# A change to a kernel

A Trainium2 kernel in Tile. Each change is traced through the code before it is run; then its result is given, and at the end why.

## The inputs

From the reference program:

~~~python
kernel_name = 'mk_prb_d1_jaxref_r8_2b400a'
_drawn_inputs = setup_inputs
def setup_inputs(seed: int=0):
    np.random.seed(seed)
    _w = jnp.asarray
    def _L0_attn_setup():
        import jax, jax.numpy as jnp
        import numpy as np
        B, S, D, H, F = (4, 1024, 128, 16, 64)
        DK = D // H
        EPS = 1e-06
        def _heads(x, W, b):
            y = jnp.einsum('bsd,de->bse', x, W) + b
            return y.reshape(x.shape[0], x.shape[1], H, DK).transpose(0, 2, 1, 3)
        key = jax.random.key(seed)
        ks = jax.random.split(key, 6)
        scale = 1.0 / np.sqrt(D)
        x = jax.random.normal(ks[0], (B, S, D), dtype=jnp.float32)
        Wq = jax.random.normal(ks[1], (D, D), dtype=jnp.float32) * scale
        Wk = jax.random.normal(ks[2], (D, D), dtype=jnp.float32) * scale
        Wv = jax.random.normal(ks[3], (D, D), dtype=jnp.float32) * scale
        Wo = jax.random.normal(ks[4], (D, D), dtype=jnp.float32) * scale
        rw = jax.random.normal(ks[5], (H, DK, F), dtype=jnp.float32) / np.sqrt(DK)
        zb = jnp.zeros((D,), dtype=jnp.float32)
        return {'x': x, 'Wq': Wq, 'bq': zb, 'Wk': Wk, 'bk': zb, 'Wv': Wv, 'bv': zb, 'Wo': Wo, 'bo': zb, 'rw': rw}
    _L0_attn_in = _L0_attn_setup()
    def _L0_ffn_setup():
        import jax, jax.numpy as jnp
        import numpy as np
        E, H, I = (8, 128, 512)
        B, S = (4, 256)
        key = jax.random.key(seed)
        k0, k1, k2, k3 = jax.random.split(key, 4)
        s = 0.02
        return {'hidden_states': jax.random.normal(k0, (B, S, H), dtype=jnp.float32), 'w1': jax.random.normal(k1, (E, H, I), dtype=jnp.float32) * s, 'b1': jnp.zeros((E, I), dtype=jnp.float32), 'w2': jax.random.normal(k2, (E, I, H), dtype=jnp.float32) * s, 'b2': jnp.zeros((E, H), dtype=jnp.float32), 'wr': jax.random.normal(k3, (H, E), dtype=jnp.float32) * s, 'br': jnp.zeros((E,), dtype=jnp.float32)}
    _L0_ffn_in = _L0_ffn_setup()
    _d = {'L0_attn_x': _L0_attn_in['x'], 'L0_attn_Wq': _L0_attn_in['Wq'], 'L0_attn_bq': _L0_attn_in['bq'], 'L0_attn_Wk': _L0_attn_in['Wk'], 'L0_attn_bk': _L0_attn_in['bk'], 'L0_attn_Wv': _L0_attn_in['Wv'], 'L0_attn_bv': _L0_attn_in['bv'], 'L0_attn_Wo': _L0_attn_in['Wo'], 'L0_attn_bo': _L0_attn_in['bo'], 'L0_attn_rw': _L0_attn_in['rw'], 'L0_ffn_w1': _L0_ffn_in['w1'], 'L0_ffn_b1': _L0_ffn_in['b1'], 'L0_ffn_w2': _L0_ffn_in['w2'], 'L0_ffn_b2': _L0_ffn_in['b2'], 'L0_ffn_wr': _L0_ffn_in['wr'], 'L0_ffn_br': _L0_ffn_in['br']}
    _x0 = _d['L0_attn_x']
    _d['L0_attn_x'] = jax.random.normal(jax.random.fold_in(jax.random.key(seed), 1), (16, 256, 128), dtype=_x0.dtype)
    del _x0
    return _d
def setup_inputs(seed=0):
    import zlib
    import numpy as np
    out = dict(_drawn_inputs(seed))
    spreads = {'L0_attn_bq': (0.0, 0.8),
     'L0_attn_bk': (0.0, 0.8),
     'L0_attn_bv': (0.0, 0.1),
     'L0_attn_bo': (0.0, 0.1),
     'L0_ffn_b1': (0.0, 0.636),
     'L0_ffn_b2': (0.0, 0.1),
     'L0_ffn_br': (0.0, 0.1)}
    factors = {}
    for name, (base, spread) in spreads.items():
        noise = np.random.default_rng([zlib.crc32(name.encode()), seed]).standard_normal(out[name].shape)
        drawn = base * np.exp(spread * noise) if base else spread * noise
        out[name] = jnp.asarray(drawn.astype(out[name].dtype))
    for name, factor in factors.items():
        out[name] = (out[name] * factor).astype(out[name].dtype)
    return out
~~~

## The kernel

This version passes the check below.

~~~python
from contextlib import ExitStack
import concourse.bass as bass
import concourse.tile as tile
from concourse import mybir
from concourse._compat import with_exitstack
from concourse.masks import make_identity, make_upper_triangular
F32 = mybir.dt.float32
I32 = mybir.dt.int32
AF = mybir.ActivationFunctionType
ALU = mybir.AluOpType
AX = mybir.AxisListType
PSUM = bass.MemoryType.PSUM
DRAM = bass.MemoryType.DRAM
P = 128
B, S, D = 16, 256, 128
NTOK = B * S
NT = NTOK // P
H, DK, F = 16, 8, 64
HF = H * F
NPAIR = H // 2
Q = 32
KW = P + 1
E, I = 8, 512
NC = I // P
NSLOT = NT + E - 1
W1O, W2O, B1O, B2O = 0, I, 2 * I, 2 * I + NC
WROW = B2O + D
EPS = 1e-6
LN_EPS = 1e-5
CHUNK_B = 4
NCHUNK = B // CHUNK_B
CT = 2 * CHUNK_B
NONE = NTOK
AHEAD = 3
FFN_FROM, FFN_TO = 4, 15
_COLS = {}
_n = 0
for _k, _w in [
    ("wv", D), ("wr", E), ("bv", D), ("br", E), ("bo", D),
    ("wq", D), ("wk", D), ("bq", 1), ("bk", 1), ("rwf", 2 * P), ("wo", D),
]:
    _COLS[_k] = (_n, _n + _w)
    _n += _w
CW = _n
CW0 = _COLS["bo"][1]
@with_exitstack
def attn_plus_top1_moe(ctx: ExitStack, tc: tile.TileContext, x, cpack, wpack, out):
    nc = tc.nc
    const = ctx.enter_context(tc.tile_pool(name="const", bufs=1))
    route = ctx.enter_context(tc.tile_pool(name="route", bufs=1))
    wpool = ctx.enter_context(tc.tile_pool(name="wpool", bufs=AHEAD + 2))
    xpool = ctx.enter_context(tc.tile_pool(name="xpool", bufs=AHEAD + 2))
    norm = ctx.enter_context(tc.tile_pool(name="norm", bufs=4))
    xnp = ctx.enter_context(tc.tile_pool(name="xnp", bufs=2))
    work = ctx.enter_context(tc.tile_pool(name="work", bufs=2))
    work3 = ctx.enter_context(tc.tile_pool(name="work3", bufs=3))
    dram = ctx.enter_context(tc.tile_pool(name="dram", bufs=1, space=DRAM))
    ps_f = ctx.enter_context(tc.tile_pool(name="ps_f", bufs=4, space=PSUM))
    ps_sm = ctx.enter_context(tc.tile_pool(name="ps_sm", bufs=3, space=PSUM))
    ps_h = ctx.enter_context(tc.tile_pool(name="ps_h", bufs=1, space=PSUM))
    x_v = x.rearrange("b (p j) d -> p b j d", j=2)
    out_v = out.rearrange("b (p j) d -> p b j d", j=2)
    xc = []
    for c in range(NCHUNK):
        t = const.tile([P, CHUNK_B, 2, D], F32, name=f"x_{c}")
        step = 2 if c == 0 else CHUNK_B
        for i in range(0, CHUNK_B, step):
            b0 = c * CHUNK_B + i
            nc.sync.dma_start(out=t[:, i : i + step], in_=x_v[:, b0 : b0 + step])
        xc.append(t)
    cw0 = const.tile([P, CW0], F32, name="cw0")
    nc.scalar.dma_start(out=cw0, in_=cpack[:, :CW0])
    cw1 = const.tile([P, CW - CW0], F32, name="cw1")
    nc.scalar.dma_start(out=cw1, in_=cpack[:, CW0:])
    def cst(k):
        a, z = _COLS[k]
        return cw0[:, a:z] if z <= CW0 else cw1[:, a - CW0 : z - CW0]
    wvr = cw0[:, : D + E]
    bv_bc, br_bc, bo_bc = cst("bv"), cst("br"), cst("bo")
    ident = const.tile([P, P], F32, name="ident")
    make_identity(nc, ident)
    tri = const.tile([P, P], F32, name="tri")
    make_upper_triangular(nc, tri, val=1.0, diag=True)
    ones = const.tile([P, P], F32, name="ones")
    nc.gpsimd.memset(ones, 1.0)
    zeros = const.tile([1, P], F32, name="zeros")
    nc.vector.memset(zeros, 0.0)
    iota_i = const.tile([P, P], I32, name="iota_i")
    nc.gpsimd.iota(iota_i, pattern=[[1, P]], base=0, channel_multiplier=0)
    iota_f = const.tile([P, P], F32, name="iota_f")
    nc.vector.tensor_copy(iota_f, iota_i)
    pid_i = const.tile([P, 1], I32, name="pid_i")
    nc.gpsimd.iota(pid_i, pattern=[[1, 1]], base=0, channel_multiplier=1)
    pid_f = const.tile([P, 1], F32, name="pid_f")
    nc.vector.tensor_copy(pid_f, pid_i)
    tok_i = const.tile([P, NT], I32, name="tok_i")
    nc.gpsimd.iota(tok_i, pattern=[[S, B], [1, 2]], base=-NONE, channel_multiplier=2)
    tok_f = const.tile([P, NT], F32, name="tok_f")
    nc.vector.tensor_copy(tok_f, tok_i)
    slot_i = const.tile([P, NSLOT], I32, name="slot_i")
    nc.gpsimd.iota(slot_i, pattern=[[P, NSLOT]], base=0, channel_multiplier=1)
    slot_f = const.tile([P, NSLOT], F32, name="slot_f")
    nc.vector.tensor_copy(slot_f, slot_i)
    hid_i = const.tile([P, 1], I32, name="hid_i")
    nc.vector.tensor_scalar(hid_i, pid_i, 3, 1, ALU.logical_shift_right, ALU.bitwise_and)
    hid_f = const.tile([P, 1], F32, name="hid_f")
    nc.vector.tensor_copy(hid_f, hid_i)
    hmask = const.tile([P, P], F32, name="hmask")
    nc.vector.tensor_scalar(hmask[:, :F], hid_f.to_broadcast([P, F]), 0.0, None, ALU.is_equal)
    nc.vector.tensor_scalar(hmask[:, F:], hid_f.to_broadcast([P, F]), 1.0, None, ALU.is_equal)
    xd = dram.tile([NTOK + 1, D], F32, name="xd")
    yd = dram.tile([NTOK + NSLOT * P, D], F32, name="yd")
    xd_v = xd[:NTOK].rearrange("(b p j) d -> p b j d", p=P, j=2)
    yd_v = yd[:NTOK].rearrange("(b p j) d -> p b j d", p=P, j=2)
    kps = []
    for i in range(2):
        t = const.tile([P, 2, NPAIR, KW], F32, name=f"kp_{i}")
        nc.gpsimd.memset(t[:, :, :, P:], EPS)
        kps.append(t)
    xnT, vaug = [], []
    lg = route.tile([P, NT, E], F32, name="lg")
    nc.sync.dma_start(out=xd[NTOK:], in_=zeros)
    def layernorm(c):
        xf = xc[c].rearrange("p b j d -> p (b j) d")
        st = norm.tile([P, CHUNK_B, 6], F32, name="st")
        for i in range(CHUNK_B):
            nc.vector.bn_stats(st[:, i, :], xc[c][:, i].rearrange("p j d -> p d j"))
        st3 = st.rearrange("p b (j s) -> p (b j) s", s=3)
        var = norm.tile([P, CT], F32, name="var")
        nc.vector.tensor_scalar(var, st3[:, :, 2], 1.0 / D, LN_EPS, ALU.mult, ALU.add)
        sd = norm.tile([P, CT], F32, name="sd")
        nc.scalar.activation(sd, var, AF.Sqrt)
        rs = norm.tile([P, CT], F32, name="rs")
        nc.vector.reciprocal(rs, sd)
        nc.vector.tensor_mul(rs, rs, var)
        nc.vector.tensor_add(sd, sd, rs)
        nc.vector.tensor_scalar_mul(sd, sd, 0.5)
        rstd = norm.tile([P, CT], F32, name="rstd")
        nc.vector.reciprocal(rstd, sd)
        nmr = norm.tile([P, CT], F32, name="nmr")
        nc.vector.scalar_tensor_tensor(nmr, st3[:, :, 1], -1.0, rstd, ALU.mult, ALU.mult)
        xn_c = xnp.tile([P, CT, D], F32, tag="xn", name="xn")
        xnT_c = xnp.tile([P, CT, P], F32, tag="xnT", name="xnT", bufs=3)
        va_c = const.tile([P, CT, NPAIR, Q], F32, name=f"va_{c}")
        nc.gpsimd.memset(va_c[:, :, :, Q // 2 :], 1.0)
        for i in range(CT):
            nc.scalar.activation(
                xn_c[:, i, :], xf[:, i, :], AF.Identity, bias=nmr[:, i : i + 1], scale=rstd[:, i : i + 1]
            )
        nc.sync.dma_start(
            out=xd_v[:, c * CHUNK_B : (c + 1) * CHUNK_B], in_=xn_c.rearrange("p (b j) d -> p b j d", j=2)
        )
        for g in range(CT // 4):
            pt = ps_sm.tile([P, 4, P], F32, tag="sm", name="pt")
            for i in range(4):
                nc.tensor.transpose(pt[:, i, :], xn_c[:, 4 * g + i, :], ident)
            nc.scalar.copy(xnT_c[:, 4 * g : 4 * g + 4, :], pt)
        for g in range(CT // 2):
            pv = ps_f.tile([P, 2, D + E], F32, tag="f", name="pv")
            for i in range(2):
                nc.tensor.matmul(pv[:, i, :], xnT_c[:, 2 * g + i, :], wvr, start=True, stop=True)
            i0 = c * CT + 2 * g
            nc.vector.tensor_add(
                lg[:, i0 : i0 + 2, :], pv[:, :, D:], br_bc.unsqueeze(1).to_broadcast([P, 2, E])
            )
            nc.vector.tensor_add(
                va_c[:, 2 * g : 2 * g + 2, :, : Q // 2],
                pv[:, :, :D].rearrange("p t (h d) -> p t h d", d=Q // 2),
                bv_bc.rearrange("p (h d) -> p h d", d=Q // 2).unsqueeze(1).to_broadcast([P, 2, NPAIR, Q // 2]),
            )
        xnT.append(xnT_c)
        vaug.append(va_c)
    rt = {}
    def routing():
        def bc_e(a):
            return a.unsqueeze(2).to_broadcast([P, NT, E])
        m1 = route.tile([P, NT], F32, name="m1")
        nc.vector.tensor_reduce(m1, lg, AX.X, ALU.max)
        oh = route.tile([P, NT, E], F32, name="oh")
        nc.vector.tensor_tensor(oh, lg, bc_e(m1), ALU.is_equal)
        rank = route.tile([P, E], F32, name="rank")
        nc.vector.tensor_scalar(rank, iota_f[:, :E], -1.0, float(E), ALU.mult, ALU.add)
        nc.vector.tensor_mul(oh, oh, rank.unsqueeze(1).to_broadcast([P, NT, E]))
        first = route.tile([P, NT], F32, name="first")
        nc.vector.tensor_reduce(first, oh, AX.X, ALU.max)
        nc.vector.tensor_tensor(oh, oh, bc_e(first), ALU.is_equal)
        ohf = oh.rearrange("p t e -> p (t e)")
        pref_ps = ps_sm.tile([P, NT, E], F32, tag="sm", name="pref_ps")
        nc.tensor.matmul(pref_ps.rearrange("p t e -> p (t e)"), tri, ohf, start=True, stop=True)
        tot_ps = ps_sm.tile([P, NT, E], F32, tag="sm", name="tot_ps")
        nc.tensor.matmul(tot_ps.rearrange("p t e -> p (t e)"), ones, ohf, start=True, stop=True)
        tot = route.tile([P, E, NT], F32, name="tot")
        nc.vector.tensor_copy(tot, tot_ps.rearrange("p t e -> p e t"))
        one_et = route.tile([P, E * NT], F32, name="one_et")
        nc.vector.memset(one_et, 1.0)
        run = route.tile([P, E, NT], F32, name="run")
        nc.vector.tensor_tensor_scan(
            run.rearrange("p e t -> p (e t)"), one_et, tot.rearrange("p e t -> p (e t)"), 0.0, ALU.mult, ALU.add
        )
        cnt = route.tile([P, E], F32, name="cnt")
        nc.vector.tensor_reduce(cnt, tot, AX.X, ALU.add)
        gt = route.tile([P, E, NT], F32, name="gt")
        edge = route.tile([P, NT], F32, name="edge")
        nc.vector.tensor_scalar_mul(edge, iota_f[:, :NT], float(P))
        nc.vector.tensor_tensor(
            gt,
            cnt.unsqueeze(2).to_broadcast([P, E, NT]),
            edge.unsqueeze(1).to_broadcast([P, E, NT]),
            ALU.is_gt,
        )
        ntile = route.tile([P, E], F32, name="ntile")
        nc.vector.tensor_reduce(ntile, gt, AX.X, ALU.add)
        cum = route.tile([P, E], F32, name="cum")
        nc.vector.tensor_tensor_scan(cum, one_et[:, :E], ntile, 0.0, ALU.mult, ALU.add)
        off = route.tile([P, E], F32, name="off")
        nc.vector.tensor_sub(off, cum, ntile)
        nc.vector.tensor_scalar(off, off, float(P), -1.0, ALU.mult, ALU.add)
        nc.vector.tensor_sub(off, off, run[:, :, NT - 1])
        nc.vector.tensor_add(off, off, cnt)
        nc.vector.tensor_sub(run, run, tot)
        nc.vector.tensor_add(run, run, off.unsqueeze(2).to_broadcast([P, E, NT]))
        slot = route.tile([P, NT, E], F32, name="slot")
        nc.vector.tensor_add(slot, pref_ps, run.rearrange("p e t -> p t e"))
        nc.vector.tensor_mul(slot, slot, oh)
        dest_f = route.tile([P, NT], F32, name="dest_f")
        nc.vector.tensor_reduce(dest_f, slot, AX.X, ALU.add)
        dest = route.tile([P, NT], I32, name="dest")
        nc.vector.tensor_copy(dest, dest_f)
        lo_i = route.tile([P, NT], I32, name="lo_i")
        nc.vector.tensor_scalar(lo_i, dest, P - 1, None, ALU.bitwise_and)
        hi_i = route.tile([P, NT], I32, name="hi_i")
        nc.vector.tensor_scalar(hi_i, dest, 7, None, ALU.logical_shift_right)
        lo_f = route.tile([P, NT], F32, name="lo_f")
        nc.vector.tensor_copy(lo_f, lo_i)
        hi_f = route.tile([P, NT], F32, name="hi_f")
        nc.vector.tensor_copy(hi_f, hi_i)
        high = route.tile([P, NT, NSLOT], F32, name="high")
        nc.vector.tensor_tensor(
            high,
            iota_f[:, :NSLOT].unsqueeze(1).to_broadcast([P, NT, NSLOT]),
            hi_f.unsqueeze(2).to_broadcast([P, NT, NSLOT]),
            ALU.is_equal,
        )
        nc.vector.tensor_mul(high, high, tok_f.unsqueeze(2).to_broadcast([P, NT, NSLOT]))
        ps_tok = ps_sm.tile([P, NSLOT], F32, tag="sm", name="ps_tok")
        for g in range(NT // CT):
            tiles = slice(g * CT, (g + 1) * CT)
            low = xnp.tile([P, CT, P], F32, tag="xn", name="low")
            nc.vector.tensor_tensor(
                low,
                iota_f.unsqueeze(1).to_broadcast([P, CT, P]),
                lo_f[:, tiles].unsqueeze(2).to_broadcast([P, CT, P]),
                ALU.is_equal,
            )
            for i in range(g * CT, (g + 1) * CT):
                nc.tensor.matmul(ps_tok, low[:, i % CT, :], high[:, i, :], start=(i == 0), stop=(i == NT - 1))
        token = route.tile([P, NSLOT], I32, name="token")
        routed = nc.vector.tensor_scalar_add(token, ps_tok, float(NONE))
        spare = route.tile([P, NSLOT], F32, name="spare")
        nc.vector.scalar_tensor_tensor(spare, ps_tok, 0.0, slot_f, ALU.is_equal, ALU.mult)
        row = route.tile([P, NSLOT], I32, name="row")
        nc.vector.scalar_tensor_tensor(row, spare, float(NONE), ps_tok, ALU.add, ALU.add)
        le = route.tile([1, NSLOT, E], F32, name="le")
        nc.vector.tensor_tensor(
            le,
            cum[:1].unsqueeze(1).to_broadcast([1, NSLOT, E]),
            iota_f[:1, :NSLOT].unsqueeze(2).to_broadcast([1, NSLOT, E]),
            ALU.is_le,
        )
        exp_f = route.tile([1, NSLOT], F32, name="exp_f")
        nc.vector.tensor_reduce(exp_f, le, AX.X, ALU.add)
        expert = route.tile([1, NSLOT], I32, name="expert")
        nc.vector.tensor_scalar_min(expert, exp_f, float(E - 1))
        lg2 = route.tile([P, NT, E], F32, name="lg2")
        nc.vector.scalar_tensor_tensor(lg2, oh, -3.0e38, lg, ALU.mult, ALU.add)
        gate = route.tile([P, NT], F32, name="gate")
        nc.vector.tensor_reduce(gate, lg2, AX.X, ALU.max)
        nc.vector.tensor_sub(gate, gate, m1)
        nc.scalar.activation(gate, gate, AF.Exp)
        nc.vector.tensor_scalar_add(gate, gate, 1.0)
        nc.vector.reciprocal(gate, gate)
        rt.update(token=token, row=row, expert=expert, gate=gate, routed=routed)
    def after(ins, earlier, why, kind=mybir.DependencyClass.Sync):
        tc.add_manual_dep(
            ins.ins,
            earlier.ins.name,
            mybir.DependencyInfo(kind, mybir.DependencyReason.DATA),
            reason=why,
        )
    proj, feats = {}, {}
    def project(k):
        c, i0 = 4 * k // CT, 4 * k % CT
        rhs = xnT[c][:, i0 : i0 + 4, :].rearrange("p t k -> p (t k)")
        res = []
        for w, bias, name in (("wk", "bk", "kT"), ("wq", "bq", "qT")):
            pp = ps_sm.tile([P, 512], F32, tag="sm", name="pp")
            nc.tensor.matmul(pp, cst(w), rhs, start=True, stop=True)
            t = work.tile([P, 4, P], F32, name=name)
            nc.scalar.activation(t.rearrange("p t k -> p (t k)"), pp, AF.Identity, bias=cst(bias))
            res.append(t)
        proj[k] = res
    def key_features(b):
        kT = proj[b // 2][0]
        kp = kps[b % 2]
        pk = [ps_f.tile([P, 2, 2 * P], F32, tag="f", name="pk") for _ in range(4)]
        for t in range(2):
            for g in range(4):
                rows = slice(Q * g, Q * g + Q)
                nc.tensor.matmul(
                    pk[g][:, t, :], kT[rows, 2 * (b % 2) + t, :], cst("rwf")[rows], start=True, stop=True
                )
        for g in range(4):
            nc.scalar.activation(
                kp[:, :, 2 * g : 2 * g + 2, :P], pk[g].rearrange("p t (j f) -> p t j f", f=P), AF.Relu
            )
    def query_features(k, i):
        qT = proj[k][1].rearrange("p t k -> p (t k)")
        if i == 0:
            feats[k] = work.tile([P, NPAIR, 4 * P], F32, name="qpT")
        pq = [ps_f.tile([P, 512], F32, tag="f", name="pq") for _ in range(4)]
        for u in range(2):
            cols = slice(u * S, (u + 1) * S)
            for g in range(4):
                rows = slice(Q * g, Q * g + Q)
                nc.tensor.matmul(
                    pq[g][:, cols],
                    cst("rwf")[rows, i * P : (i + 1) * P],
                    qT[rows, cols],
                    start=True,
                    stop=True,
                )
        for g in range(4):
            nc.vector.tensor_scalar(feats[k][:, 2 * g + i, :], pq[g], 0.0, EPS, ALU.max, ALU.add)
    state = {}
    def keys_values(b):
        c, bl = b // CHUNK_B, b % CHUNK_B
        kp = kps[b % 2]
        pkv = ps_sm.tile([P, 2, KW], F32, tag="sm", name="pkv")
        for r in range(2):
            for t in range(2):
                for q in range(4):
                    j = 4 * r + q
                    nc.tensor.matmul(
                        pkv[Q * q : Q * q + Q, r, :],
                        vaug[c][:, 2 * bl + t, j, :],
                        kp[:, t, j, :],
                        start=(t == 0),
                        stop=(t == 1),
                    )
        kvm = work.tile([P, 2, P], F32, name="kvm")
        for r in range(2):
            nc.vector.scalar_tensor_tensor(
                kvm[:, r, :], pkv[:, r, :P], pkv[:, r, P:], hmask, ALU.add, ALU.mult
            )
        state[b] = kvm
    def transpose_kv(b):
        kvm = state[b]
        pt = ps_sm.tile([P, 2, P], F32, tag="sm", name="pt_kv")
        for r in range(2):
            nc.tensor.transpose(pt[:, r, :], kvm[:, r, :], ident)
        nd = work.tile([P, 2, 4, Q], F32, name="nd")
        nc.scalar.copy(nd.rearrange("p r q c -> p r (q c)"), pt)
        state[b] = nd
    def attend(b):
        nd = state[b]
        qpT = feats[b // 2]
        cols = slice((b % 2) * S, (b % 2 + 1) * S)
        pa = ps_sm.tile([P, 2, S], F32, tag="sm", name="pa")
        for r in range(2):
            for q in range(4):
                nc.tensor.matmul(
                    pa[Q * q : Q * q + Q, r, :], nd[:, r, q, :], qpT[:, 4 * r + q, cols], start=True, stop=True
                )
        at = work.tile([P, 2, S // Q, 2, 2, DK], F32, name="at")
        nc.vector.transpose(at.rearrange("p r b a h d -> p (r b a h d)"), pa.rearrange("p r s -> p (r s)"))
        den = work.tile([P, 2, S // Q, 2], F32, name="den")
        nc.vector.tensor_scalar_add(den, at[:, :, :, 1, :, 0], EPS)
        nc.vector.reciprocal(den, den)
        att = work.tile([P, S // Q, 2, 2, DK], F32, name="att")
        for r in range(2):
            nc.vector.tensor_mul(
                att[:, :, r], at[:, r, :, 0], den[:, r].unsqueeze(3).to_broadcast([P, S // Q, 2, DK])
            )
        attT = work.tile([P, 2, P], F32, name="attT")
        nc.vector.transpose(attT.rearrange("p t k -> p (t k)"), att.rearrange("p b r h d -> p (b r h d)"))
        state[b] = attT
    def output(b):
        c, bl = b // CHUNK_B, b % CHUNK_B
        attT = state.pop(b)
        pw = ps_sm.tile([P, 2, D], F32, tag="sm", name="pw")
        for t in range(2):
            nc.tensor.matmul(pw[:, t, :], attT[:, t, :], cst("wo"), start=True, stop=True)
        nc.vector.tensor_add(xc[c][:, bl], pw, xc[c][:, bl])
    def add_bias(c):
        xf = xc[c].rearrange("p b j d -> p (b j) d")
        ins = nc.vector.tensor_add(xf, xf, bo_bc.unsqueeze(1).to_broadcast([P, CT, D]))
        after(ins, rt["routed"], "behind the routing", mybir.DependencyClass.NoSync)
    def fetch_y(b0, n):
        yg = work3.tile([P, n, 2, D], F32, name="yg")
        ins = nc.sync.dma_start(out=yg, in_=yd_v[:, b0 : b0 + n])
        for sc in scattered:
            after(ins, sc, "the rows of all tokens are in place")
        for b in range(b0, b0 + n):
            ygs[b] = yg[:, b - b0]
    def combine(b):
        c, bl = b // CHUNK_B, b % CHUNK_B
        res = work3.tile([P, 2, D], F32, name="res")
        for t in range(2):
            i = 2 * b + t
            nc.vector.scalar_tensor_tensor(
                res[:, t, :], ygs[b][:, t, :], rt["gate"][:, i : i + 1], xc[c][:, bl, t, :], ALU.mult, ALU.add
            )
        nc.sync.dma_start(out=out_v[:, b], in_=res)
    fs, ygs, scattered = {}, {}, []
    def ffn_fetch(s):
        xg = xpool.tile([P, D], F32, name="xg")
        nc.gpsimd.indirect_dma_start(
            out=xg,
            out_offset=None,
            in_=xd[:, :],
            in_offset=bass.IndirectOffsetOnAxis(ap=rt["token"][:, s : s + 1], axis=0),
        )
        w = wpool.tile([P, WROW], F32, name="w")
        e = nc.sync.value_load(rt["expert"][:1, s : s + 1], min_val=0, max_val=E - 1)
        nc.sync.dma_start(out=w, in_=wpack[bass.ds(e, 1)].rearrange("e p w -> (e p) w"))
        fs[s] = (w, xg)
    def ffn_in(s):
        w, xg = fs[s]
        pt = ps_sm.tile([P, P], F32, tag="sm", name="pt_x")
        nc.tensor.transpose(pt, xg, ident)
        xT = work3.tile([P, P], F32, name="xT")
        nc.vector.tensor_copy(xT, pt)
        fs[s] = (w, xT)
    def ffn_up(s):
        w, xT = fs[s]
        ph = ps_h.tile([P, NC, P], F32, tag="h", name="ph")
        hT = work3.tile([P, NC, P], F32, name="hT")
        for i in range(NC):
            nc.tensor.matmul(ph[:, i, :], w[:, W1O + i * P : W1O + (i + 1) * P], xT, start=True, stop=True)
        for i in range(NC):
            nc.scalar.activation(hT[:, i, :], ph[:, i, :], AF.Gelu, bias=w[:, B1O + i : B1O + i + 1])
        fs[s] = (w, hT)
    def ffn_down(s):
        w, hT = fs.pop(s)
        py = ps_sm.tile([P, D], F32, tag="sm", name="py")
        for i in range(NC):
            nc.tensor.matmul(
                py, hT[:, i, :], w[:, W2O + i * P : W2O + (i + 1) * P], start=(i == 0), stop=(i == NC - 1)
            )
        y = work3.tile([P, D], F32, name="y")
        nc.vector.tensor_add(y, py, w[:, B2O:])
        ins = nc.gpsimd.indirect_dma_start(
            out=yd[:, :],
            out_offset=bass.IndirectOffsetOnAxis(ap=rt["row"][:, s : s + 1], axis=0),
            in_=y,
            in_offset=None,
        )
        tc.declare_no_dep(ins.ins, group="rows", reason="the rows of other tokens")
        tc.add_to_no_dep_group("rows", ins.ins)
        scattered.append(ins)
    def ffn_step(s):
        if s == 0:
            for i in range(AHEAD):
                yield lambda i=i: ffn_fetch(i)
        if s + AHEAD < NSLOT:
            yield lambda: ffn_fetch(s + AHEAD)
        if s < NSLOT:
            yield lambda: ffn_in(s)
        if 0 <= s - 1 < NSLOT:
            yield lambda: ffn_up(s - 1)
        if 0 <= s - 2 < NSLOT:
            yield lambda: ffn_down(s - 2)
    def attn_step(b):
        k = b // 2
        if b < B:
            yield lambda: key_features(b)
        if 0 <= b - 1 < B:
            yield lambda: keys_values(b - 1)
        if b < B:
            yield lambda: query_features(k, b % 2)
        if 0 <= b - 2 < B:
            yield lambda: attend(b - 2)
        if 0 <= b - 1 < B:
            yield lambda: transpose_kv(b - 1)
        if b in (2, 3, 4, 5):
            yield lambda: add_bias(b - 2)
        if b % 2 == 1 and k + 1 < B // 2:
            yield lambda: project(k + 1)
        if 0 <= b - 3 < B:
            yield lambda: output(b - 3)
    layernorm(0)
    layernorm(1)
    project(0)
    ffn_units = [u for s in range(NSLOT + 2) for u in ffn_step(s)]
    n_ffn = 0
    combined = 0
    for b in range(B + 3):
        if b == 1:
            layernorm(2)
        if b == 2:
            layernorm(3)
            routing()
        units = list(attn_step(b))
        share = 0.0
        if b >= FFN_FROM:
            left = max(1, FFN_TO - b)
            share = (len(ffn_units) - n_ffn) / left / len(units)
        due = 0.0
        for u in units:
            u()
            due += share
            while due >= 1.0 and n_ffn < len(ffn_units):
                ffn_units[n_ffn]()
                n_ffn += 1
                due -= 1.0
        if b >= FFN_TO:
            while n_ffn < len(ffn_units):
                ffn_units[n_ffn]()
                n_ffn += 1
            while combined <= b - 4 and combined < 8 * (b - FFN_TO + 1):
                if combined % 2 == 0:
                    fetch_y(combined, 2)
                combine(combined)
                combined += 1
    while combined < B:
        if combined % 2 == 0:
            fetch_y(combined, 2)
        combine(combined)
        combined += 1
def kernel(**inputs):
    import numpy as np
    import concourse.bacc as bacc
    from concourse.bass_utils import run_bass_kernel_spmd
    def a(n):
        return np.asarray(inputs[n])
    rw = a("L0_attn_rw")
    cpack = np.zeros((P, CW), dtype=np.float32)
    def put(k, v):
        cpack[:, _COLS[k][0] : _COLS[k][1]] = v
    for k, n in (("wv", "attn_Wv"), ("wq", "attn_Wq"), ("wk", "attn_Wk"), ("wr", "ffn_wr")):
        put(k, a(f"L0_{n}"))
    put("wo", a("L0_attn_Wo").reshape(2, 4, 2 * DK, D).transpose(1, 0, 2, 3).reshape(D, D))
    for k, n in (("bv", "attn_bv"), ("bo", "attn_bo"), ("br", "ffn_br")):
        put(k, a(f"L0_{n}")[None, :])
    for k, n in (("bq", "attn_bq"), ("bk", "attn_bk")):
        put(k, a(f"L0_{n}")[:, None])
    for h in range(H):
        rows = slice(h * DK, (h + 1) * DK)
        cf = _COLS["rwf"][0] + (h % 4) * F
        cpack[rows, cf : cf + F] = rw[h]
    arrays = {"x": np.ascontiguousarray(a("L0_attn_x")), "cpack": cpack}
    w1 = np.asarray(inputs["L0_ffn_w1"])
    w2 = np.asarray(inputs["L0_ffn_w2"]).reshape(E, NC, P, D).transpose(0, 2, 1, 3).reshape(E, P, NC * D)
    b1 = np.asarray(inputs["L0_ffn_b1"]).reshape(E, NC, P).transpose(0, 2, 1)
    b2 = np.broadcast_to(np.asarray(inputs["L0_ffn_b2"])[:, None, :], (E, P, D))
    arrays["wpack"] = np.ascontiguousarray(np.concatenate([w1, w2, b1, b2], axis=2))
    nc = bacc.Bacc("TRN2", target_bir_lowering=False, num_devices=1)
    fed, args = {}, []
    for n, v in arrays.items():
        fed[f"in_{n}_dram"] = v
        args.append(nc.dram_tensor(f"in_{n}_dram", v.shape, mybir.dt.from_np(v.dtype), kind="ExternalInput").ap())
    out = nc.dram_tensor("out_dram", (B, S, D), F32, kind="ExternalOutput").ap()
    with tile.TileContext(nc) as tc:
        attn_plus_top1_moe(tc, *args, out)
    r = run_bass_kernel_spmd(nc, [fed], core_ids=[0])
    return r.results[0]["out_dram"]
~~~

## The check

Each version is built for the chip and then run in the instruction-level simulator with its race detector on. The run must end, and the outputs must be finite and agree with the reference within bounds. A version can fail by a data race, a semaphore race, a deadlock, NaN or inf, wrong values, a read of memory that it has not written, or a refusal by the build. The simulator fills memory that was never written with NaN and refuses most reads of bytes that still belong to an earlier tile. Tile gives a tile its slot at its first write; tiles of one tag take their slots in the order in which the code first writes them, while other ready work may be reordered; a deadlock over slots is found when the kernel is built. The race detector takes semaphore waits and drains, with what follows from them, as order. Queue order serves between TensorE's matmuls and transposes, except in the row-tile case below; on another engine it does not order a compute instruction's write after an earlier compute instruction's read, whatever the distance. It also counts as data races, when nothing orders them, two engines on one PSUM bank and 32-partition quadrant, reads included; two matmuls from different row tiles of one tiling mode into one bank and quadrant; and two Pool instructions in which different Q7 cores both read or both write the same 16 partitions, the cores being counted from each operand's start partition. A wait on an engine's compute instruction covers its earlier compute instructions. Most reads of SBUF or PSUM bytes last written under another tensor's name are refused, padding included.

## Change 1, to the kernel above

~~~diff
--- before.py
+++ after.py
@@ -32,7 +32,7 @@
 CT = 2 * CHUNK_B
 NONE = NTOK
 AHEAD = 3
-FFN_FROM, FFN_TO = 4, 15
+FFN_FROM, FFN_TO = 3, 14
 _COLS = {}
 _n = 0
 for _k, _w in [
@@ -120,7 +120,8 @@
     xnT, vaug = [], []
     lg = route.tile([P, NT, E], F32, name="lg")
     nc.sync.dma_start(out=xd[NTOK:], in_=zeros)
-    def layernorm(c):
+    stats = {}
+    def statistics(c):
         xf = xc[c].rearrange("p b j d -> p (b j) d")
         st = norm.tile([P, CHUNK_B, 6], F32, name="st")
         for i in range(CHUNK_B):
@@ -139,8 +140,11 @@
         nc.vector.reciprocal(rstd, sd)
         nmr = norm.tile([P, CT], F32, name="nmr")
         nc.vector.scalar_tensor_tensor(nmr, st3[:, :, 1], -1.0, rstd, ALU.mult, ALU.mult)
+        stats[c] = (xf, rstd, nmr)
+    def layernorm(c):
+        xf, rstd, nmr = stats[c]
         xn_c = xnp.tile([P, CT, D], F32, tag="xn", name="xn")
-        xnT_c = xnp.tile([P, CT, P], F32, tag="xnT", name="xnT", bufs=3)
+        xnT_c = xnp.tile([P, CT, P], F32, tag="xnT", name="xnT", bufs=4)
         va_c = const.tile([P, CT, NPAIR, Q], F32, name=f"va_{c}")
         nc.gpsimd.memset(va_c[:, :, :, Q // 2 :], 1.0)
         for i in range(CT):
@@ -190,7 +194,9 @@
         tot_ps = ps_sm.tile([P, NT, E], F32, tag="sm", name="tot_ps")
         nc.tensor.matmul(tot_ps.rearrange("p t e -> p (t e)"), ones, ohf, start=True, stop=True)
         tot = route.tile([P, E, NT], F32, name="tot")
-        nc.vector.tensor_copy(tot, tot_ps.rearrange("p t e -> p e t"))
+        nc.scalar.copy(tot, tot_ps.rearrange("p t e -> p e t"))
+        pref = route.tile([P, NT, E], F32, name="pref")
+        nc.scalar.copy(pref, pref_ps)
         one_et = route.tile([P, E * NT], F32, name="one_et")
         nc.vector.memset(one_et, 1.0)
         run = route.tile([P, E, NT], F32, name="run")
@@ -220,7 +226,7 @@
         nc.vector.tensor_sub(run, run, tot)
         nc.vector.tensor_add(run, run, off.unsqueeze(2).to_broadcast([P, E, NT]))
         slot = route.tile([P, NT, E], F32, name="slot")
-        nc.vector.tensor_add(slot, pref_ps, run.rearrange("p e t -> p t e"))
+        nc.vector.tensor_add(slot, pref, run.rearrange("p e t -> p t e"))
         nc.vector.tensor_mul(slot, slot, oh)
         dest_f = route.tile([P, NT], F32, name="dest_f")
         nc.vector.tensor_reduce(dest_f, slot, AX.X, ALU.add)
@@ -242,18 +248,22 @@
             ALU.is_equal,
         )
         nc.vector.tensor_mul(high, high, tok_f.unsqueeze(2).to_broadcast([P, NT, NSLOT]))
-        ps_tok = ps_sm.tile([P, NSLOT], F32, tag="sm", name="ps_tok")
-        for g in range(NT // CT):
-            tiles = slice(g * CT, (g + 1) * CT)
-            low = xnp.tile([P, CT, P], F32, tag="xn", name="low")
-            nc.vector.tensor_tensor(
-                low,
-                iota_f.unsqueeze(1).to_broadcast([P, CT, P]),
-                lo_f[:, tiles].unsqueeze(2).to_broadcast([P, CT, P]),
-                ALU.is_equal,
-            )
-            for i in range(g * CT, (g + 1) * CT):
-                nc.tensor.matmul(ps_tok, low[:, i % CT, :], high[:, i, :], start=(i == 0), stop=(i == NT - 1))
+        rt.update(lo_f=lo_f, high=high, oh=oh, m1=m1, cum=cum)
+        rt["ps_tok"] = ps_h.tile([P, NSLOT], F32, tag="h", name="ps_tok")
+    def invert(g):
+        ps_tok, lo_f, high = rt["ps_tok"], rt["lo_f"], rt["high"]
+        tiles = slice(g * CT, (g + 1) * CT)
+        low = xnp.tile([P, CT, P], F32, tag="xn", name="low")
+        nc.vector.tensor_tensor(
+            low,
+            iota_f.unsqueeze(1).to_broadcast([P, CT, P]),
+            lo_f[:, tiles].unsqueeze(2).to_broadcast([P, CT, P]),
+            ALU.is_equal,
+        )
+        for i in range(g * CT, (g + 1) * CT):
+            nc.tensor.matmul(ps_tok, low[:, i % CT, :], high[:, i, :], start=(i == 0), stop=(i == NT - 1))
+    def slots():
+        ps_tok, cum = rt["ps_tok"], rt["cum"]
         token = route.tile([P, NSLOT], I32, name="token")
         routed = nc.vector.tensor_scalar_add(token, ps_tok, float(NONE))
         spare = route.tile([P, NSLOT], F32, name="spare")
@@ -271,6 +281,9 @@
         nc.vector.tensor_reduce(exp_f, le, AX.X, ALU.add)
         expert = route.tile([1, NSLOT], I32, name="expert")
         nc.vector.tensor_scalar_min(expert, exp_f, float(E - 1))
+        rt.update(token=token, row=row, expert=expert, routed=routed)
+    def gates():
+        oh, m1 = rt["oh"], rt["m1"]
         lg2 = route.tile([P, NT, E], F32, name="lg2")
         nc.vector.scalar_tensor_tensor(lg2, oh, -3.0e38, lg, ALU.mult, ALU.add)
         gate = route.tile([P, NT], F32, name="gate")
@@ -279,7 +292,7 @@
         nc.scalar.activation(gate, gate, AF.Exp)
         nc.vector.tensor_scalar_add(gate, gate, 1.0)
         nc.vector.reciprocal(gate, gate)
-        rt.update(token=token, row=row, expert=expert, gate=gate, routed=routed)
+        rt["gate"] = gate
     def after(ins, earlier, why, kind=mybir.DependencyClass.Sync):
         tc.add_manual_dep(
             ins.ins,
@@ -396,7 +409,7 @@
         ins = nc.vector.tensor_add(xf, xf, bo_bc.unsqueeze(1).to_broadcast([P, CT, D]))
         after(ins, rt["routed"], "behind the routing", mybir.DependencyClass.NoSync)
     def fetch_y(b0, n):
-        yg = work3.tile([P, n, 2, D], F32, name="yg")
+        yg = work.tile([P, n, 2, D], F32, name="yg")
         ins = nc.sync.dma_start(out=yg, in_=yd_v[:, b0 : b0 + n])
         for sc in scattered:
             after(ins, sc, "the rows of all tokens are in place")
@@ -404,7 +417,7 @@
             ygs[b] = yg[:, b - b0]
     def combine(b):
         c, bl = b // CHUNK_B, b % CHUNK_B
-        res = work3.tile([P, 2, D], F32, name="res")
+        res = work.tile([P, 2, D], F32, name="res")
         for t in range(2):
             i = 2 * b + t
             nc.vector.scalar_tensor_tensor(
@@ -476,10 +489,10 @@
             yield lambda: key_features(b)
         if 0 <= b - 1 < B:
             yield lambda: keys_values(b - 1)
+        if 0 <= b - 2 < B:
+            yield lambda: attend(b - 2)
         if b < B:
             yield lambda: query_features(k, b % 2)
-        if 0 <= b - 2 < B:
-            yield lambda: attend(b - 2)
         if 0 <= b - 1 < B:
             yield lambda: transpose_kv(b - 1)
         if b in (2, 3, 4, 5):
@@ -488,19 +501,20 @@
             yield lambda: project(k + 1)
         if 0 <= b - 3 < B:
             yield lambda: output(b - 3)
-    layernorm(0)
-    layernorm(1)
+    for c in range(NCHUNK):
+        statistics(c)
+    for c in range(NCHUNK):
+        layernorm(c)
     project(0)
+    routing()
     ffn_units = [u for s in range(NSLOT + 2) for u in ffn_step(s)]
     n_ffn = 0
     combined = 0
     for b in range(B + 3):
+        units = list(attn_step(b))
         if b == 1:
-            layernorm(2)
-        if b == 2:
-            layernorm(3)
-            routing()
-        units = list(attn_step(b))
+            units[1:1] = [lambda: invert(0), lambda: invert(1)]
+            units[4:4] = [lambda: invert(2), lambda: invert(3), slots, gates]
         share = 0.0
         if b >= FFN_FROM:
             left = max(1, FFN_TO - b)
~~~

### Trace

**Step 1, the diff in order.**
- `FFN_FROM, FFN_TO` goes from 4, 15 to 3, 14.
- `layernorm` splits into `statistics(c)` (pool `norm`) and `layernorm(c)`, joined by `stats`.
- Tag `xnT` goes from 3 to 4 slots.
- `tot` is copied by ScalarE. A new SBUF tile `pref` takes a ScalarE copy of `pref_ps`, and `slot` reads it.
- `ps_tok` moves from `ps_sm` to `ps_h`, tag `h`, with one slot.
- The rest of routing becomes `invert(g)`, `slots`, `gates`, linked through `rt`.
- `yg` and `res` move from `work3` (3 slots) to `work` (2).
- `attend` is issued before `query_features`.
- All statistics, all layernorms, `project(0)` and `routing()` precede the loop. At b=1 the new units are spliced in.

**Step 2, norm slots.** Do four statistics calls before any layernorm exceed `bufs=4`? Each of `st`, `var`, `sd`, `rs`, `rstd`, `nmr` is made once per c, so exactly four tiles per tag. `rstd` and `nmr` of c=0 stay live until the activations of `layernorm(0)`, and no fifth tile asks for a slot. `stats[c] = (xf, rstd, nmr)` supplies every name that `layernorm` uses.

**Step 3, xn and xnT.** `xnT` has four tiles in four slots, live until `project(7)`; none waits. Tag `xn` is first written as xn0, xn1, xn2, xn3, low0 to low3 over two slots. xn2 waits for xn0's transposes and its DMA into `xd`, which depend on nothing later. low0 waits likewise for xn2. low2 waits for the eight matmuls of `invert(0)`, written earlier. There is no cycle.

**Step 4, the splice at b=1.** `attn_step(1)` gives [key_features(1), keys_values(0), query_features(0,1), transpose_kv(0), project(1)]. `units[1:1]` gives [kf, inv0, inv1, kv, qf, tkv, proj]. `units[4:4]` then inserts after kv: [kf, inv0, inv1, kv, inv2, inv3, slots, gates, qf, tkv, proj]. The inverts run 0 to 3 before `slots`. The lambdas carry constants, and the generator's own `b` stays 1 for this list. `share` is 0 at b=1, so no FFN unit intrudes.

**Step 5, the ps_tok group.** Indices: g=0 covers i=0..7 with `start` at i=0; g=2 covers 16..23; g=3 covers 24..31 with `stop` at 31. `low[:, i % CT, :]` gives 0..7 each time. Can another start flag clear its bits while the group is open across `keys_values`? The Trainium skill's PSUM page limits the clear to the written bank and quadrants. `pkv` is in `ps_sm`, while `ps_tok` holds the sole `ps_h` bank; the first `ph` is written in `ffn_up(0)`, after `slots`. The accumulating matmuls use all 128 rows, so no row tile shares the bank. Banks total 4+3+1 = 8. `ph` waits only for the reads by `token`, `spare` and `row`, all earlier.

**Step 6, ScalarE copies.** `tot_ps.rearrange("p t e -> p e t")` is an fp32 strided PSUM read into contiguous [128,8,32] SBUF, legal for ScalarE. `pref` [128,32,8] matches `pref_ps`. Both are written before the `run` scan and the `slot` add. The add now has two SBUF inputs, both from partition 0, so the quadrant hazard is absent. Each PSUM tile has ScalarE as its only reader after the matmul, and Tile supplies the waits.

**Step 7, names.** `invert` needs `ps_tok`, `lo_f`, `high`; `slots` needs `ps_tok`, `cum`; `gates` needs `oh`, `m1`, and `lg` from the outer scope. `rt.update(lo_f=lo_f, high=high, oh=oh, m1=m1, cum=cum)` and, for `ps_tok`, the assignment to `rt["ps_tok"]` after it give all. Is `oh` overwritten before `gates`? After the second `is_equal` it is only read. `rt["routed"]` is set at b=1 and first used by `add_bias(0)` at b=2. `gate` is first used at b=14.

**Step 8, attend earlier.** At b=2 `attend(0)` reads `state[0]`, the `nd` of `transpose_kv(0)` at b=1, and `feats[0]`, filled at b=0 and b=1. At b=4 `attend(2)` reads `feats[1]`, then `query_features(2,0)` takes the slot of `feats[0]`, last read by `attend(1)` at b=3. At b=17 `attend(15)` reads `feats[7]`. `attT` of b-2 is created before `output(b-3)` releases its own; two are live and two slots exist. b-4 was released one step earlier.

**Step 9, xc order.** Could `output(0)` meet `add_bias(0)` in the wrong order? `add_bias(0)` is at b=2 and `output(0)` at b=3. `add_bias(3)` is at b=5, `output(12)` at b=15. Both are tracked accesses of `xc`, and every layernorm read precedes them.

**Step 10, FFN and combine.** FFN starts at b=3: `token`, `row`, `expert` exist from b=1, and all of `xd` is written by code before the loop, so the gather's dependency covers it. At b=14 the flush runs all remaining units before any `fetch_y`, so `scattered` has 39 entries. Then `combined` runs 0..7 (limit 8); `output(11)` is already issued and `combine` reaches only 7. b=15: 8..11. b=16: 12. b=17: 13. b=18: 14; the tail does 15. `combine(13)` uses the pair fetched at 12. With two `yg` slots, pair 4 waits for combines of pair 0, all written before. `res` waits for its output DMA only.

**Step 11, space in bytes per partition, 32-byte padding.** Default tags follow the given names, else the `x_{c}` tiles would share one slot.
- const: x 16384, cw0 1600, cw1 2592, seven 512 tiles 3584, small ones 704, kp 16512, va 32768: 74144.
- route: nine 1024 tiles 9216, ten 128 tiles 1280, five 32 tiles 160, high 4992, five 160 tiles 800, le 1248: 17696.
- wpool 5×4640 = 23200; xpool 2560; norm 4×256 = 1024; xnp 8192+16384 = 24576.
- work 2×29824 = 59648 (qpT 16384; kT, qT, at, yg 2048 each; kvm, nd, att, attT, res 1024 each; den 128).
- work3 3×3072 = 9216.

The sum is 212064. The skill's SBUF page gives about 208 KiB usable, leaving about 750 bytes. The growth is 4096+1024−2048−1024 = 2048. The total fits, narrowly; small builder constants are not printed.

**Step 12, queue order and slot cycles.** The `sm` ring of three at b=1 sees `pkv`, `pt_kv`, `pp`, each evacuated by an instruction that needs only earlier work. The b=1 Vector work waits on PE matmuls written before it. `value_load` on sync waits for `expert`, which needs no later sync DMA. No cycle appears.

**Step 13, weighing.** No certain fault was found. The riskiest new access is `ps_tok`, held open across other work; the dedicated `ps_h` bank and the position of `ffn_up(0)` after `slots` close it. The leftover risk is the SBUF margin of about 750 bytes, which would appear as a build refusal. The forecast is a pass.

Verdict before the run: it passes the check (chance of passing: 87 in 100).

### Result

The version passed the check.

## Why change 1 passed

A near version deadlocked:

~~~text
DeadlockException: Deadlock detected!
Tile xnT_356 (needed by I-373, InstTensorCopy from kernel.py::161) is waiting for a slot of tag 'xnT' (without tag= or offset=, a tile's tag is its name) of pool 'xnp' (bufs=3); all of that tag's slots are held by xnT_221, xnT_266, xnT_311.
If the tiles on a line above must be live at the same time, raise bufs= for their tag or give some of them another tag.
  line 577, in kernel: with tile.TileContext(nc) as tc:
~~~

From that version to this one:

~~~diff
--- before.py
+++ after.py
@@ -145,5 +145,5 @@
         xf, rstd, nmr = stats[c]
         xn_c = xnp.tile([P, CT, D], F32, tag="xn", name="xn")
-        xnT_c = xnp.tile([P, CT, P], F32, tag="xnT", name="xnT", bufs=3)
+        xnT_c = xnp.tile([P, CT, P], F32, tag="xnT", name="xnT", bufs=4)
         va_c = const.tile([P, CT, NPAIR, Q], F32, name=f"va_{c}")
         nc.gpsimd.memset(va_c[:, :, :, Q // 2 :], 1.0)
@@ -410,5 +410,5 @@
         after(ins, rt["routed"], "behind the routing", mybir.DependencyClass.NoSync)
     def fetch_y(b0, n):
-        yg = work3.tile([P, n, 2, D], F32, name="yg")
+        yg = work.tile([P, n, 2, D], F32, name="yg")
         ins = nc.sync.dma_start(out=yg, in_=yd_v[:, b0 : b0 + n])
         for sc in scattered:
@@ -418,5 +418,5 @@
     def combine(b):
         c, bl = b // CHUNK_B, b % CHUNK_B
-        res = work3.tile([P, 2, D], F32, name="res")
+        res = work.tile([P, 2, D], F32, name="res")
         for t in range(2):
             i = 2 * b + t
~~~

The easiest break is tag `xnT`. The loop `for c in range(NCHUNK): layernorm(c)` now writes four `xnT_c` tiles before the main loop. `project(k)` reads `xnT[4 * k // CT]`, so the chunk 0 tile is still needed by `project(1)`, issued at b=1, and chunk 1 by `project(2)` and `project(3)`. The line that holds is `xnp.tile([P, CT, P], F32, tag="xnT", name="xnT", bufs=4)`: the fourth tile takes a free slot.

With `bufs=3` the near version stopped at build. Tile xnT_356, wanted by an InstTensorCopy (by the code, `nc.scalar.copy(xnT_c[...], pt)` of `layernorm(3)`), waited while xnT_221, xnT_266 and xnT_311 held all slots. The likely circle: that copy empties a `pt` of tag `sm`; `project(1)`'s `pp` is first written later in that tag's order, behind `pt`, `pref_ps` and `tot_ps`; `routing` also needs `lg` from all four chunks. So the release of chunk 0 sits behind the blocked copy.

The starting kernel passed with three slots because `layernorm(3)` was called at b=2, after `project(1)` at b=1. The deciding rule, slots handed out in the code's first-write order, is stated with the check; the message confirms the exhausted tag. Tile rejects that version, so nothing reaches a chip.

The trace in hindsight. The forecast was right. Step 3 decided it: "four tiles in four slots". It did not work out that three would lock, and step 13 ranked `ps_tok` as riskiest although the `xnT` slot count is the closer edge. Recounting step 11 gives const 74144, route 17696 and the total 212064, against about 208 KiB; the pass settles the doubt over the margin of about 750 bytes in this build. It also settles the `ps_tok` group for the checker only. No step rested on a guess beyond the unprinted builder constants noted in step 11.

To carry over. When producer calls are hoisted ahead of the loop that consumes them, count the tiles of each tag live at once and compare with `bufs`. Check whether the last reader of the oldest tile is now issued after the first write of the tile that wants its slot.
